# A change to a kernel

A Trainium2 kernel in Tile. Each change is traced through the code before it is run; then its result is given, and at the end why.

## The kernel

This version passes the check below.

~~~python
from contextlib import ExitStack
import concourse.bass as bass
import concourse.tile as tile
from concourse import mybir
from concourse.masks import make_identity
from concourse._compat import with_exitstack
F32 = mybir.dt.float32
U32 = mybir.dt.uint32
AF = mybir.ActivationFunctionType
ALU = mybir.AluOpType
AX = mybir.AxisListType
P = 128
EPS = 1e-5
C_MK, C_MV, C_MR, C_W, C_U, C_B1, C_B3, C_S1, C_S3, C_END = 0, 2, 4, 6, 8, 10, 26, 42, 46, 50
@with_exitstack
def kernel_body(
    ctx: ExitStack,
    tc: tile.TileContext,
    x: bass.AP,
    wa: bass.AP,
    cols: bass.AP,
    gw: bass.AP,
    gb: bass.AP,
    w1: bass.AP,
    w3: bass.AP,
    w2: bass.AP,
    b2: bass.AP,
    ws1: bass.AP,
    ws3: bass.AP,
    ws2: bass.AP,
    out: bass.AP,
):
    nc = tc.nc
    B, T, C = x.shape
    E = w1.shape[0]
    F = w1.shape[3]
    FS = ws1.shape[2]
    NT, NC, NF, NS = T // P, C // P, F // P, FS // P
    H = C // 4
    PSUM = bass.MemoryType.PSUM
    const = ctx.enter_context(tc.tile_pool(name="const", bufs=1))
    xp = ctx.enter_context(tc.tile_pool(name="xp", bufs=2))
    wk = ctx.enter_context(tc.tile_pool(name="wk", bufs=2))
    sm = ctx.enter_context(tc.tile_pool(name="sm", bufs=2))
    ps_h = ctx.enter_context(tc.tile_pool(name="ps_h", bufs=2, space=PSUM))
    ps_y = ctx.enter_context(tc.tile_pool(name="ps_y", bufs=2, space=PSUM))
    ps_a = ctx.enter_context(tc.tile_pool(name="ps_a", bufs=2, space=PSUM))
    def rows(a):
        return a.rearrange("(t p) c -> p t c", p=P)
    def load_x(b):
        t = xp.tile([P, NT, C], F32, tag="x", name=f"x{b}", bufs=3)
        nc.sync.dma_start(out=t, in_=rows(x[b]))
        return t
    x_next = load_x(0)
    colt = const.tile([P, C_END], F32, tag="cols", name="colt")
    nc.scalar.dma_start(out=colt, in_=cols)
    wat = []
    for i in range(4):
        t = const.tile([P, NC, C], F32, tag=f"wa{i}", name=f"wa{i}")
        nc.scalar.dma_start(out=t, in_=wa[i])
        wat.append(t)
    wkT, wvT, wrT, woT = wat
    ident = const.tile([P, P], F32, tag="ident", name="ident")
    make_identity(nc, ident)
    eps = const.tile([P, 1], F32, tag="eps", name="eps")
    nc.vector.memset(eps, EPS)
    iota = const.tile([P, NT, E], F32, tag="iota", name="iota")
    iota_u = const.tile([P, NT, E], U32, tag="iota_u", name="iota_u")
    nc.gpsimd.iota(iota_u, pattern=[[0, NT], [1, E]], base=0, channel_multiplier=0)
    nc.vector.tensor_copy(iota, iota_u)
    gwt = const.tile([P, NC, E], F32, tag="gw", name="gwt")
    nc.gpsimd.dma_start(out=gwt, in_=gw)
    gbt = const.tile([P, E], F32, tag="gb", name="gbt")
    nc.gpsimd.dma_start(out=gbt, in_=gb.to_broadcast([P, E]))
    b2t = const.tile([P, C], F32, tag="b2", name="b2t")
    nc.vector.memset(b2t, 0.0)
    nc.gpsimd.dma_start(out=b2t[: E + 1, :], in_=b2)
    ws1t = const.tile([P, NC, FS], F32, tag="ws1", name="ws1t")
    ws3t = const.tile([P, NC, FS], F32, tag="ws3", name="ws3t")
    ws2t = const.tile([P, NS, C], F32, tag="ws2", name="ws2t")
    for t, src in ((ws1t, ws1), (ws3t, ws3), (ws2t, ws2)):
        nc.gpsimd.dma_start(out=t, in_=src)
    w1t, w3t, w2t = [], [], []
    for e in range(E):
        for held, src, k, n, tag in ((w1t, w1, NC, F, "w1"), (w3t, w3, NC, F, "w3"), (w2t, w2, NF, C, "w2")):
            t = const.tile([P, k, n], F32, tag=f"{tag}_{e}", name=f"{tag}_{e}")
            nc.sync.dma_start(out=t, in_=src[e])
            held.append(t)
    ew = const.tile([P, NC], F32, tag="ew", name="ew")
    nc.scalar.activation(ew, colt[:, C_W : C_W + NC], AF.Exp, scale=1.0 / T)
    u = const.tile([P, NC], F32, tag="u", name="u")
    nc.vector.tensor_scalar(u, colt[:, C_U : C_U + NC], 1.0 / T, None, ALU.mult)
    for w, c in ((wkT, C_MK), (wvT, C_MV), (wrT, C_MR)):
        m = colt[:, c + 1 : c + 2]
        f = sm.tile([P, 1], F32, tag="fac", name=f"fac{c}")
        nc.vector.tensor_scalar(f, m, -1.0, 1.0, ALU.mult, ALU.add)
        nc.vector.tensor_add(f, f, m)
        nc.vector.tensor_scalar(w[:, 1, :], w[:, 1, :], f, None, ALU.mult)
    def stats(srcs, what):
        st = sm.tile([P, NT, 6], F32, tag=f"st_{what[0]}", name=f"st_{what}")
        mv = sm.tile([P, NT, 2], F32, tag=f"mv_{what[0]}", name=f"mv_{what}")
        rs = sm.tile([P, NT], F32, tag=f"rs_{what[0]}", name=f"rs_{what}")
        for t in range(NT):
            nc.vector.bn_stats(st[:, t, :], srcs[t])
            nc.vector.bn_aggr(mv[:, t, :], st[:, t, :])
        nc.scalar.activation(rs, mv[:, :, 1], AF.Sqrt, bias=eps)
        nc.vector.reciprocal(rs, rs)
        return mv, rs
    def normalise(dst, src, mv, rs, t):
        nc.vector.tensor_scalar(dst, src, mv[:, t, 0:1], rs[:, t : t + 1], ALU.subtract, ALU.mult)
    def transposed(src, c, name):
        p = ps_a.tile([P, T], F32, tag="a", name=name)
        for t in range(NT):
            nc.tensor.transpose(p[:, t * P : (t + 1) * P], src[:, t, c * P : (c + 1) * P], ident)
        return p
    def attention(b, xt, res):
        mv, rs = stats([xt[:, t, :] for t in range(NT)], f"a{b}")
        xn = wk.tile([P, NT, C], F32, tag="xn", bufs=1, name=f"xn{b}")
        for t in range(NT):
            normalise(xn[:, t, :], xt[:, t, :], mv, rs, t)
        yield
        x0 = wk.tile([P, T], F32, tag="x0", bufs=1, name=f"x0_{b}")
        x1 = wk.tile([P, T], F32, tag="x1", name=f"x1_{b}")
        nc.scalar.copy(x0, transposed(xn, 0, f"pt0_{b}"))
        nc.vector.tensor_copy(x1, transposed(xn, 1, f"pt1_{b}"))
        xx = wk.tile([P, T], F32, tag="xx", bufs=1, name=f"xx{b}")
        nc.gpsimd.memset(xx[:H, 0:1], 0.0)
        nc.gpsimd.memset(xx[H:P, T - 1 : T], 0.0)
        nc.vector.tensor_copy(xx[:H, 1:T], x0[:H, 0 : T - 1])
        nc.vector.tensor_copy(xx[H:P, 0 : T - 1], x0[H:P, 1:T])
        d = wk.tile([P, T], F32, tag="d", bufs=1, name=f"d{b}")
        nc.gpsimd.tensor_tensor(d, x0, xx, ALU.subtract)
        mixed = {}
        for n, c in (("r", C_MR), ("k", C_MK), ("v", C_MV)):
            m = wk.tile([P, T], F32, tag=f"m{n}", bufs=1, name=f"m{n}{b}")
            nc.vector.scalar_tensor_tensor(m, d, colt[:, c : c + 1], xx, ALU.mult, ALU.add)
            mixed[n] = m
        yield
        g = wk.tile([P, NC, T], F32, tag="g", name=f"g{b}")
        def project(w, n, o):
            p = ps_a.tile([P, T], F32, tag="a", name=f"p{n}{b}_{o}")
            for c, r in enumerate((mixed[n], x1)):
                nc.tensor.matmul(p, w[:, c, o * P : (o + 1) * P], r, start=(c == 0), stop=(c == NC - 1))
            return p
        sr = wk.tile([P, NC, T], F32, tag="sr", bufs=1, name=f"sr{b}")
        for o in range(NC):
            nc.scalar.activation(sr[:, o, :], project(wrT, "r", o), AF.Sigmoid)
        yield
        for o in range(NC):
            def work(n):
                return wk.tile([P, T], F32, tag=n, name=f"{n}{b}_{o}")
            ek, eku = work("ek"), work("eku")
            pk = project(wkT, "k", o)
            nc.scalar.activation(ek, pk, AF.Exp)
            nc.scalar.activation(eku, pk, AF.Exp, bias=u[:, o : o + 1])
            pv = project(wvT, "v", o)
            ekv, ev = work("ekv"), work("ev")
            nc.vector.tensor_mul(ekv, ek, pv)
            nc.vector.tensor_mul(ev, eku, pv)
            sa, sb = work("sa"), work("sb")
            decay = ew[:, o : o + 1].to_broadcast([P, T - 1])
            for s, src in ((sa, ekv), (sb, ek)):
                nc.gpsimd.memset(s[:, 0:1], 0.0)
                nc.vector.tensor_tensor_scan(s[:, 1:T], decay, src[:, 0 : T - 1], 0.0, ALU.mult, ALU.add)
            nc.gpsimd.tensor_tensor(sa, sa, ev, ALU.add)
            nc.gpsimd.tensor_tensor(sb, sb, eku, ALU.add)
            nc.gpsimd.tensor_tensor(sa, sa, sr[:, o, :], ALU.mult)
            nc.vector.reciprocal(sb, sb)
            nc.vector.tensor_mul(g[:, o, :], sa, sb)
            yield
        py = []
        for j in range(NT // 2):
            p = ps_a.tile([P, 2, C], F32, tag="a", name=f"po{b}_{j}")
            for i in range(2):
                t = 2 * j + i
                for c in range(NC):
                    nc.tensor.matmul(
                        p[:, i, :], g[:, c, t * P : (t + 1) * P], woT[:, c, :], start=(c == 0), stop=(c == NC - 1)
                    )
                py.append(p[:, i, :])
        mv, rs = stats(py, f"b{b}")
        x2 = xp.tile([P, NT, C], F32, tag="x2", name=f"x2_{b}")
        for t in range(NT):
            normalise(x2[:, t, :], py[t], mv, rs, t)
        nc.gpsimd.tensor_tensor(x2, x2, xt, ALU.add)
        mv, rs = stats([x2[:, t, :] for t in range(NT)], f"c{b}")
        xn2 = wk.tile([P, NT, C], F32, tag="xn2", bufs=1, name=f"xn2_{b}")
        for t in range(NT):
            normalise(xn2[:, t, :], x2[:, t, :], mv, rs, t)
        yield
        xT = wk.tile([P, NC, T], F32, tag="xT", name=f"xT{b}")
        nc.scalar.copy(xT[:, 0, :], transposed(xn2, 0, f"pu0_{b}"))
        nc.vector.tensor_copy(xT[:, 1, :], transposed(xn2, 1, f"pu1_{b}"))
        yield
        pg = ps_a.tile([P, NT, E], F32, tag="a", name=f"pg{b}")
        for t in range(NT):
            for c in range(NC):
                nc.tensor.matmul(
                    pg[:, t, :], xT[:, c, t * P : (t + 1) * P], gwt[:, c, :], start=(c == 0), stop=(c == NC - 1)
                )
        def small(n, k=E, dt=F32):
            return sm.tile([P, NT, k], dt, tag=n, name=f"{n}{b}")
        sc, mx, tot = small("sc"), small("mx", 1), small("tot", 1)
        for t in range(NT):
            nc.vector.tensor_add(sc[:, t, :], gbt, pg[:, t, :])
        nc.vector.tensor_reduce(mx, sc, AX.X, ALU.max)
        nc.vector.tensor_sub(sc, sc, mx.to_broadcast([P, NT, E]))
        nc.scalar.activation(sc, sc, AF.Exp)
        nc.vector.tensor_reduce(tot, sc, AX.X, ALU.add)
        nc.vector.reciprocal(tot, tot)
        nc.vector.tensor_mul(sc, sc, tot.to_broadcast([P, NT, E]))
        top, idx, idf = small("top", 8), small("idx", 8, U32), small("idf", 8)
        for t in range(NT):
            nc.vector.max(top[:, t, :], sc[:, t, :])
            nc.vector.max_index(idx[:, t, :], top[:, t, :], sc[:, t, :])
        nc.vector.tensor_copy(idf, idx)
        gate = sm.tile([P, NT, P], F32, tag="gate", name=f"gate{b}")
        nc.gpsimd.memset(gate, 0.0)
        nc.gpsimd.memset(gate[:, :, E : E + 1], 1.0)
        one, two = small("one"), small("two")
        for k, h in ((0, one), (1, two)):
            nc.vector.tensor_tensor(h, iota, idf[:, :, k : k + 1].to_broadcast([P, NT, E]), ALU.is_equal)
            nc.vector.tensor_mul(h, h, top[:, :, k : k + 1].to_broadcast([P, NT, E]))
        nc.vector.tensor_add(gate[:, :, 0:E], one, two)
        yield
        gT = wk.tile([P, T], F32, tag="gT", name=f"gT{b}")
        nc.scalar.copy(gT, transposed(gate, 0, f"pgt{b}"))
        res.update(x2=x2, xT=xT, gate=gate, gT=gT)
    def hidden(xT, wa_, wb_, ca, cb, n, tag, name, bufs):
        h = wk.tile([P, n, T], F32, tag=tag, name=name, bufs=bufs)
        for f in range(n):
            pa = ps_h.tile([P, T], F32, tag="h1", name=f"{name}_pa{f}")
            pb = ps_h.tile([P, T], F32, tag="h3", name=f"{name}_pb{f}")
            for p, w in ((pa, wa_), (pb, wb_)):
                for c in range(NC):
                    nc.tensor.matmul(
                        p, w[:, c, f * P : (f + 1) * P], xT[:, c, :], start=(c == 0), stop=(c == NC - 1)
                    )
            s = wk.tile([P, T], F32, tag="silu", name=f"{name}_s{f}", bufs=3)
            nc.scalar.activation(s, pa, AF.Silu, bias=colt[:, ca + f : ca + f + 1])
            nc.vector.scalar_tensor_tensor(h[:, f, :], pb, colt[:, cb + f : cb + f + 1], s, ALU.add, ALU.mult)
        return h
    def experts(b, held, side):
        x2, xT, gate, gT = held["x2"], held["xT"], held["gate"], held["gT"]
        acc = xp.tile([P, NT, C], F32, tag="acc", name=f"acc{b}")
        def outputs(h, w, n, e):
            for j in range(NT // 2):
                p = ps_y.tile([P, 2, C], F32, tag="y", name=f"py{b}_{e}_{j}")
                for i in range(2):
                    t = 2 * j + i
                    tok = slice(t * P, (t + 1) * P)
                    for f in range(n):
                        nc.tensor.matmul(
                            p[:, i, :], h[:, f, tok], w[:, f, :], start=(f == 0), stop=(f == n - 1 and e >= 0)
                        )
                    if e < 0:
                        nc.tensor.matmul(p[:, i, :], gT[:, tok], b2t, start=False, stop=True)
                if e < 0:
                    nc.scalar.copy(acc[:, 2 * j : 2 * j + 2, :], p)
                    continue
                for i in range(2):
                    t = 2 * j + i
                    nc.vector.scalar_tensor_tensor(
                        acc[:, t, :], p[:, i, :], gate[:, t, e : e + 1], acc[:, t, :], ALU.mult, ALU.add
                    )
        hs = hidden(xT, ws1t, ws3t, C_S1, C_S3, NS, "hs", f"hs{b}", 1)
        last = (hs, ws2t, NS, -1)
        next(side, None)
        for e in range(E):
            h = hidden(xT, w1t[e], w3t[e], C_B1 + NF * e, C_B3 + NF * e, NF, "he", f"h{b}_{e}", 2)
            outputs(*last)
            last = (h, w2t[e], NF, e)
            next(side, None)
        for _ in side:
            pass
        outputs(*last)
        mv, rs = stats([acc[:, t, :] for t in range(NT)], f"d{b}")
        for t in range(NT):
            normalise(acc[:, t, :], acc[:, t, :], mv, rs, t)
        nc.gpsimd.tensor_tensor(acc, acc, x2, ALU.add)
        nc.sync.dma_start(out=rows(out[b]), in_=acc)
    held = {}
    for _ in attention(0, x_next, held):
        pass
    x_next = load_x(1) if B > 1 else None
    for b in range(B):
        following = {}
        side = attention(b + 1, x_next, following) if b + 1 < B else iter(())
        if b + 2 < B:
            x_next = load_x(b + 2)
        experts(b, held, side)
        held = following
def kernel(**inputs):
    import numpy as np
    import concourse.bacc as bacc
    from concourse.bass_utils import run_bass_kernel_spmd
    a = {n: np.asarray(v) for n, v in inputs.items()}
    at = {n[len("L0_attn_") :]: v for n, v in a.items() if n.startswith("L0_attn_")}
    ff = {n[len("L0_ffn_") :]: v for n, v in a.items() if n.startswith("L0_ffn_")}
    def stationary(w):
        w = np.swapaxes(w, -1, -2)
        w = w.reshape(*w.shape[:-2], w.shape[-2] // P, P, w.shape[-1])
        return np.ascontiguousarray(np.swapaxes(w, -3, -2))
    def columns(v):
        return v.reshape(-1, P).T
    arrays = {
        "x": np.ascontiguousarray(at["x"]),
        "wa": np.stack([stationary(at[n]) for n in ("Wk", "Wv", "Wr", "Wo")]),
        "cols": np.ascontiguousarray(
            np.concatenate(
                [
                    columns(v)
                    for v in (
                        at["mix_k"], at["mix_v"], at["mix_r"], at["spatial_decay"], at["spatial_first"],
                        ff["b1"], ff["b3"], ff["bs1"], ff["bs3"],
                    )
                ],
                axis=1,
            )
        ),
        "gw": stationary(ff["gate_w"]),
        "gb": ff["gate_b"].reshape(1, -1),
        "w1": stationary(ff["w1"]),
        "w3": stationary(ff["w3"]),
        "w2": stationary(ff["w2"]),
        "b2": np.concatenate([ff["b2"], ff["bs2"][None]], axis=0),
        "ws1": stationary(ff["ws1"]),
        "ws3": stationary(ff["ws3"]),
        "ws2": stationary(ff["ws2"]),
    }
    nc = bacc.Bacc("TRN2", target_bir_lowering=False, num_devices=1)
    args = [
        nc.dram_tensor(f"in_{n}", v.shape, mybir.dt.from_np(v.dtype), kind="ExternalInput").ap()
        for n, v in arrays.items()
    ]
    args.append(nc.dram_tensor("out", at["x"].shape, F32, kind="ExternalOutput").ap())
    with tile.TileContext(nc) as tc:
        kernel_body(tc, *args)
    r = run_bass_kernel_spmd(nc, [{f"in_{n}": v for n, v in arrays.items()}], core_ids=[0])
    return r.results[0]["out"]
~~~

## The check

Each version is built for the chip and then run in the instruction-level simulator with its race detector on. The run must end, and the outputs must be finite and agree with the reference within bounds. A version can fail by a data race, a semaphore race, a deadlock, NaN or inf, wrong values, a read of memory that it has not written, or a refusal by the build. The simulator fills memory that was never written with NaN and refuses most reads of bytes that still belong to an earlier tile. Tile gives a tile its slot at its first write; tiles of one tag take their slots in the order in which the code first writes them, while other ready work may be reordered; a deadlock over slots is found when the kernel is built.

## Change 1, to the kernel above

~~~diff
--- before.py
+++ after.py
@@ -11,7 +11,9 @@
 AX = mybir.AxisListType
 P = 128
 EPS = 1e-5
-C_MK, C_MV, C_MR, C_W, C_U, C_B1, C_B3, C_S1, C_S3, C_END = 0, 2, 4, 6, 8, 10, 26, 42, 46, 50
+BS = 256
+R_EXP, R_TOK, R_END, RW = 256, 257, 258, 272
+C_MK, C_MV, C_MR, C_W, C_U, C_S1, C_S3, C_END = 0, 2, 4, 6, 8, 10, 14, 18
 @with_exitstack
 def kernel_body(
     ctx: ExitStack,
@@ -21,10 +23,8 @@
     cols: bass.AP,
     gw: bass.AP,
     gb: bass.AP,
-    w1: bass.AP,
-    w3: bass.AP,
-    w2: bass.AP,
-    b2: bass.AP,
+    we: bass.AP,
+    bs2: bass.AP,
     ws1: bass.AP,
     ws3: bass.AP,
     ws2: bass.AP,
@@ -32,16 +32,29 @@
 ):
     nc = tc.nc
     B, T, C = x.shape
-    E = w1.shape[0]
-    F = w1.shape[3]
+    E, _, WE = we.shape
     FS = ws1.shape[2]
-    NT, NC, NF, NS = T // P, C // P, F // P, FS // P
+    NT, NC, NS = T // P, C // P, FS // P
+    F = (WE - C) // (2 * NC + C // P)
+    F = 256
+    NF = F // P
+    O_W1, O_W3, O_W2 = 0, NC * F, 2 * NC * F
+    O_B2 = O_W2 + NF * C
+    O_B1 = O_B2 + C
+    O_B3 = O_B1 + NF
+    assert O_B3 + NF == WE
     H = C // 4
+    N = B * T
+    full = [max(0, -((E * (BS - 1) - 2 * T * (b + 1)) // BS)) for b in range(B)]
+    NB = (2 * N - E) // BS + E
     PSUM = bass.MemoryType.PSUM
+    DRAM = bass.MemoryType.DRAM
     const = ctx.enter_context(tc.tile_pool(name="const", bufs=1))
     xp = ctx.enter_context(tc.tile_pool(name="xp", bufs=2))
     wk = ctx.enter_context(tc.tile_pool(name="wk", bufs=2))
     sm = ctx.enter_context(tc.tile_pool(name="sm", bufs=2))
+    wp = ctx.enter_context(tc.tile_pool(name="wp", bufs=3))
+    dram = ctx.enter_context(tc.tile_pool(name="dram", bufs=1, space=DRAM))
     ps_h = ctx.enter_context(tc.tile_pool(name="ps_h", bufs=2, space=PSUM))
     ps_y = ctx.enter_context(tc.tile_pool(name="ps_y", bufs=2, space=PSUM))
     ps_a = ctx.enter_context(tc.tile_pool(name="ps_a", bufs=2, space=PSUM))
@@ -51,6 +64,22 @@
         t = xp.tile([P, NT, C], F32, tag="x", name=f"x{b}", bufs=3)
         nc.sync.dma_start(out=t, in_=rows(x[b]))
         return t
+    LAST = NB - full[B - 2]
+    STRETCH = N + BS
+    NR = E * STRETCH + LAST * BS
+    xbuf = dram.tile([NR, RW], F32, tag="xbuf", name="xbuf")
+    ybuf = dram.tile([2 * N, C], F32, tag="ybuf", name="ybuf")
+    AFTER = mybir.DependencyInfo(mybir.DependencyClass.Sync, mybir.DependencyReason.DATA)
+    stored = {"x": [], "y": []}
+    def store(what, ins):
+        tc.declare_no_dep(ins.ins, group=f"{what}_stores", reason="rows of their own")
+        tc.declare_no_dep(ins.ins, group=f"{what}_loads", reason="rows of their own")
+        tc.add_to_no_dep_group(f"{what}_stores", ins.ins)
+        stored[what].append(ins.ins.name)
+    def load(what, ins, names):
+        tc.add_to_no_dep_group(f"{what}_loads", ins.ins)
+        for n in names:
+            tc.add_manual_dep(ins.ins, n, AFTER, reason="the rows that it reads")
     x_next = load_x(0)
     colt = const.tile([P, C_END], F32, tag="cols", name="colt")
     nc.scalar.dma_start(out=colt, in_=cols)
@@ -62,30 +91,42 @@
     wkT, wvT, wrT, woT = wat
     ident = const.tile([P, P], F32, tag="ident", name="ident")
     make_identity(nc, ident)
+    ones = const.tile([P, P], F32, tag="ones", name="ones")
+    nc.vector.memset(ones, 1.0)
+    before = const.tile([P, P], F32, tag="before", name="before")
+    nc.gpsimd.affine_select(
+        before, ones, pattern=[[1, P]], compare_op=ALU.is_gt, fill=0.0, base=0, channel_multiplier=-1
+    )
     eps = const.tile([P, 1], F32, tag="eps", name="eps")
     nc.vector.memset(eps, EPS)
-    iota = const.tile([P, NT, E], F32, tag="iota", name="iota")
-    iota_u = const.tile([P, NT, E], U32, tag="iota_u", name="iota_u")
-    nc.gpsimd.iota(iota_u, pattern=[[0, NT], [1, E]], base=0, channel_multiplier=0)
-    nc.vector.tensor_copy(iota, iota_u)
+    def counted(shape, pattern, name, by_partition=0):
+        u = wk.tile(shape, U32, tag="silu", name=f"{name}_u", bufs=3)
+        nc.gpsimd.iota(u, pattern=pattern, base=0, channel_multiplier=by_partition)
+        f = const.tile(shape, F32, tag=name, name=name)
+        nc.vector.tensor_copy(f, u)
+        return f
+    iota = counted([P, NT, 2, E], [[0, 2 * NT], [1, E]], "iota")
+    slot = counted([P, LAST, E], [[1, LAST], [0, E]], "slot")
+    carry = counted([P, E], [[STRETCH, E]], "carry")
+    first = counted([P, E], [[STRETCH, E]], "first")
+    rest = const.tile([P, E], F32, tag="rest", name="rest")
+    nc.vector.memset(rest, 0.0)
+    lane = counted([P, 2], [[P, 2]], "lane", 1)
+    token = counted([P, NT], [[2 * P, NT]], "token", 2)
+    blank = const.tile([P, RW], F32, tag="blank", name="blank")
+    nc.vector.memset(blank, 0.0)
+    nc.vector.tensor_scalar(blank[:, R_TOK : R_TOK + 1], token[:, 0:1], float(2 * N), None, ALU.add)
     gwt = const.tile([P, NC, E], F32, tag="gw", name="gwt")
     nc.gpsimd.dma_start(out=gwt, in_=gw)
     gbt = const.tile([P, E], F32, tag="gb", name="gbt")
     nc.gpsimd.dma_start(out=gbt, in_=gb.to_broadcast([P, E]))
-    b2t = const.tile([P, C], F32, tag="b2", name="b2t")
-    nc.vector.memset(b2t, 0.0)
-    nc.gpsimd.dma_start(out=b2t[: E + 1, :], in_=b2)
+    bs2t = const.tile([P, C], F32, tag="bs2", name="bs2t")
+    nc.gpsimd.dma_start(out=bs2t, in_=bs2.to_broadcast([P, C]))
     ws1t = const.tile([P, NC, FS], F32, tag="ws1", name="ws1t")
     ws3t = const.tile([P, NC, FS], F32, tag="ws3", name="ws3t")
     ws2t = const.tile([P, NS, C], F32, tag="ws2", name="ws2t")
     for t, src in ((ws1t, ws1), (ws3t, ws3), (ws2t, ws2)):
-        nc.gpsimd.dma_start(out=t, in_=src)
-    w1t, w3t, w2t = [], [], []
-    for e in range(E):
-        for held, src, k, n, tag in ((w1t, w1, NC, F, "w1"), (w3t, w3, NC, F, "w3"), (w2t, w2, NF, C, "w2")):
-            t = const.tile([P, k, n], F32, tag=f"{tag}_{e}", name=f"{tag}_{e}")
-            nc.sync.dma_start(out=t, in_=src[e])
-            held.append(t)
+        nc.sync.dma_start(out=t, in_=src)
     ew = const.tile([P, NC], F32, tag="ew", name="ew")
     nc.scalar.activation(ew, colt[:, C_W : C_W + NC], AF.Exp, scale=1.0 / T)
     u = const.tile([P, NC], F32, tag="u", name="u")
@@ -96,6 +137,9 @@
         nc.vector.tensor_scalar(f, m, -1.0, 1.0, ALU.mult, ALU.add)
         nc.vector.tensor_add(f, f, m)
         nc.vector.tensor_scalar(w[:, 1, :], w[:, 1, :], f, None, ALU.mult)
+    gate = const.tile([P, B, NT, 2], F32, tag="gate", name="gate")
+    x2s = dram.tile([B, P, NT * C], F32, tag="x2s", name="x2s")
+    zs = dram.tile([B, P, NT * C], F32, tag="zs", name="zs")
     def stats(srcs, what):
         st = sm.tile([P, NT, 6], F32, tag=f"st_{what[0]}", name=f"st_{what}")
         mv = sm.tile([P, NT, 2], F32, tag=f"mv_{what[0]}", name=f"mv_{what}")
@@ -113,7 +157,9 @@
         for t in range(NT):
             nc.tensor.transpose(p[:, t * P : (t + 1) * P], src[:, t, c * P : (c + 1) * P], ident)
         return p
-    def attention(b, xt, res):
+    xTs = {}
+    selected = {}
+    def attention(b, xt):
         mv, rs = stats([xt[:, t, :] for t in range(NT)], f"a{b}")
         xn = wk.tile([P, NT, C], F32, tag="xn", bufs=1, name=f"xn{b}")
         for t in range(NT):
@@ -122,7 +168,7 @@
         x0 = wk.tile([P, T], F32, tag="x0", bufs=1, name=f"x0_{b}")
         x1 = wk.tile([P, T], F32, tag="x1", name=f"x1_{b}")
         nc.scalar.copy(x0, transposed(xn, 0, f"pt0_{b}"))
-        nc.vector.tensor_copy(x1, transposed(xn, 1, f"pt1_{b}"))
+        nc.scalar.copy(x1, transposed(xn, 1, f"pt1_{b}"))
         xx = wk.tile([P, T], F32, tag="xx", bufs=1, name=f"xx{b}")
         nc.gpsimd.memset(xx[:H, 0:1], 0.0)
         nc.gpsimd.memset(xx[H:P, T - 1 : T], 0.0)
@@ -183,14 +229,17 @@
         for t in range(NT):
             normalise(x2[:, t, :], py[t], mv, rs, t)
         nc.gpsimd.tensor_tensor(x2, x2, xt, ALU.add)
+        nc.sync.dma_start(out=x2s[b], in_=x2.rearrange("p t c -> p (t c)"))
         mv, rs = stats([x2[:, t, :] for t in range(NT)], f"c{b}")
-        xn2 = wk.tile([P, NT, C], F32, tag="xn2", bufs=1, name=f"xn2_{b}")
-        for t in range(NT):
-            normalise(xn2[:, t, :], x2[:, t, :], mv, rs, t)
+        xn2 = wk.tile([P, NT, RW], F32, tag="xn2", bufs=2, name=f"xn2_{b}")
+        nc.gpsimd.memset(xn2[:, :, C:], 0.0)
+        for t in range(NT):
+            normalise(xn2[:, t, 0:C], x2[:, t, :], mv, rs, t)
         yield
-        xT = wk.tile([P, NC, T], F32, tag="xT", name=f"xT{b}")
+        xT = wk.tile([P, NC, T], F32, tag="xT", name=f"xT{b}", bufs=8)
         nc.scalar.copy(xT[:, 0, :], transposed(xn2, 0, f"pu0_{b}"))
-        nc.vector.tensor_copy(xT[:, 1, :], transposed(xn2, 1, f"pu1_{b}"))
+        nc.scalar.copy(xT[:, 1, :], transposed(xn2, 1, f"pu1_{b}"))
+        xTs[b] = xT
         yield
         pg = ps_a.tile([P, NT, E], F32, tag="a", name=f"pg{b}")
         for t in range(NT):
@@ -201,95 +250,301 @@
         def small(n, k=E, dt=F32):
             return sm.tile([P, NT, k], dt, tag=n, name=f"{n}{b}")
         sc, mx, tot = small("sc"), small("mx", 1), small("tot", 1)
-        for t in range(NT):
-            nc.vector.tensor_add(sc[:, t, :], gbt, pg[:, t, :])
+        nc.vector.tensor_tensor(sc, pg, gbt[:, None, :].to_broadcast([P, NT, E]), ALU.add)
         nc.vector.tensor_reduce(mx, sc, AX.X, ALU.max)
         nc.vector.tensor_sub(sc, sc, mx.to_broadcast([P, NT, E]))
         nc.scalar.activation(sc, sc, AF.Exp)
         nc.vector.tensor_reduce(tot, sc, AX.X, ALU.add)
         nc.vector.reciprocal(tot, tot)
         nc.vector.tensor_mul(sc, sc, tot.to_broadcast([P, NT, E]))
-        top, idx, idf = small("top", 8), small("idx", 8, U32), small("idf", 8)
+        top, idx, idf = small("top", 8), small("idx", 8, U32), small("idf", 2)
         for t in range(NT):
             nc.vector.max(top[:, t, :], sc[:, t, :])
             nc.vector.max_index(idx[:, t, :], top[:, t, :], sc[:, t, :])
-        nc.vector.tensor_copy(idf, idx)
-        gate = sm.tile([P, NT, P], F32, tag="gate", name=f"gate{b}")
-        nc.gpsimd.memset(gate, 0.0)
-        nc.gpsimd.memset(gate[:, :, E : E + 1], 1.0)
-        one, two = small("one"), small("two")
-        for k, h in ((0, one), (1, two)):
-            nc.vector.tensor_tensor(h, iota, idf[:, :, k : k + 1].to_broadcast([P, NT, E]), ALU.is_equal)
-            nc.vector.tensor_mul(h, h, top[:, :, k : k + 1].to_broadcast([P, NT, E]))
-        nc.vector.tensor_add(gate[:, :, 0:E], one, two)
+        nc.vector.tensor_copy(idf, idx[:, :, 0:2])
+        nc.vector.tensor_copy(gate[:, b], top[:, :, 0:2])
+        nc.vector.tensor_copy(xn2[:, :, R_EXP : R_EXP + 1], idx[:, :, 0:1])
+        nc.vector.tensor_scalar(xn2[:, :, R_TOK], token, float(2 * T * b), None, ALU.add)
         yield
-        gT = wk.tile([P, T], F32, tag="gT", name=f"gT{b}")
-        nc.scalar.copy(gT, transposed(gate, 0, f"pgt{b}"))
-        res.update(x2=x2, xT=xT, gate=gate, gT=gT)
-    def hidden(xT, wa_, wb_, ca, cb, n, tag, name, bufs):
-        h = wk.tile([P, n, T], F32, tag=tag, name=name, bufs=bufs)
-        for f in range(n):
-            pa = ps_h.tile([P, T], F32, tag="h1", name=f"{name}_pa{f}")
-            pb = ps_h.tile([P, T], F32, tag="h3", name=f"{name}_pb{f}")
-            for p, w in ((pa, wa_), (pb, wb_)):
+        hot = sm.tile([P, NT, 2, E], F32, tag="hot", name=f"hot{b}")
+        nc.vector.tensor_tensor(hot, iota, idf[:, :, :, None].to_broadcast([P, NT, 2, E]), ALU.is_equal)
+        both, row = small("both"), small("row")
+        nc.vector.tensor_add(both, hot[:, :, 0, :], hot[:, :, 1, :])
+        mine = sm.tile([P, E], F32, tag="mine", name=f"mine{b}")
+        nc.vector.tensor_reduce(mine, both.rearrange("p t e -> p e t"), AX.X, ALU.add)
+        pc = ps_a.tile([P, 2, E], F32, tag="a", name=f"pc{b}")
+        nc.tensor.matmul(pc[:, 0, :], before, mine, start=True, stop=True)
+        nc.tensor.matmul(pc[:, 1, :], ones, mine, start=True, stop=True)
+        nc.vector.tensor_add(row[:, 0, :], carry, pc[:, 0, :])
+        for t in range(NT - 1):
+            nc.vector.tensor_add(row[:, t + 1, :], row[:, t, :], both[:, t, :])
+        nc.vector.tensor_add(carry, carry, pc[:, 1, :])
+        nc.vector.tensor_add(rest, rest, pc[:, 1, :])
+        nc.vector.tensor_mul(hot, hot, row[:, :, None, :].to_broadcast([P, NT, 2, E]))
+        pos = small("pos", 2)
+        nc.vector.tensor_reduce(pos, hot, AX.X, ALU.add)
+        place = small("place", 2, U32)
+        nc.vector.tensor_copy(place, pos)
+        for t in range(NT):
+            for k in range(2):
+                i = nc.gpsimd.indirect_dma_start(
+                    out=xbuf[:, :],
+                    out_offset=bass.IndirectOffsetOnAxis(ap=place[:, t, k : k + 1], axis=0),
+                    in_=xn2[:, t, :],
+                    in_offset=None,
+                )
+                store("x", i)
+        yield
+        select(b)
+    def select(b):
+        last = b == B - 1
+        S = NB - full[b - 1] if last else full[b] - (full[b - 1] if b else 0)
+        if S == 0:
+            return
+        def tiny(n, shape=(P, E), dt=F32):
+            return sm.tile(list(shape), dt, tag=f"sel_{n}_{shape[1]}", name=f"sel_{n}{b}")
+        nbu, nb, C_, Cx, low = tiny("nbu", dt=U32), tiny("nb"), tiny("c"), tiny("cx"), tiny("low", (P, E + 1))
+        if last:
+            nc.vector.tensor_scalar(nb, rest, float(BS - 1), None, ALU.add)
+            nc.vector.tensor_copy(nbu, nb)
+        else:
+            nc.vector.tensor_copy(nbu, rest)
+        nc.vector.tensor_scalar(nbu, nbu, 8, None, ALU.logical_shift_right)
+        nc.vector.tensor_copy(nb, nbu)
+        nc.vector.tensor_tensor_scan(C_, ones[:, 0:E], nb, 0.0, ALU.mult, ALU.add)
+        nc.vector.tensor_sub(Cx, C_, nb)
+        bb = tiny("bb")
+        nc.vector.scalar_tensor_tensor(bb, Cx, -float(BS), first, ALU.mult, ALU.add)
+        ge, gx = tiny("ge", (P, S, E)), tiny("gx", (P, S, E))
+        def over(a):
+            return a[:, None, :].to_broadcast([P, S, E])
+        nc.vector.tensor_tensor(ge, over(C_), slot[:, 0:S, :], ALU.is_le)
+        nc.vector.tensor_tensor(gx, over(Cx), slot[:, 0:S, :], ALU.is_le)
+        nc.vector.tensor_sub(gx, gx, ge)
+        nc.vector.tensor_mul(gx, gx, over(bb))
+        at = tiny("at", (P, S, 2))
+        nc.vector.tensor_reduce(at[:, :, 0:1], gx, AX.X, ALU.add)
+        nc.vector.scalar_tensor_tensor(
+            at[:, :, 0:1], slot[:, 0:S, 0:1], float(BS), at[:, :, 0:1], ALU.mult, ALU.add
+        )
+        if last:
+            nc.vector.scalar_tensor_tensor(
+                at[:, :, 0:1], ge[:, :, E - 1 : E], float(E * STRETCH), at[:, :, 0:1], ALU.mult, ALU.add
+            )
+        nc.vector.tensor_reduce(at[:, :, 1:2], ge[:, :, 0 : E - 1], AX.X, ALU.add)
+        atu = tiny("atu", (P, S, 2), U32)
+        nc.vector.tensor_copy(atu, at)
+        if not last:
+            nc.vector.memset(low[:, 0:1], 0.0)
+            nc.vector.tensor_scalar(low[:, 1:], C_, float(S), None, ALU.min)
+            nc.vector.tensor_sub(nb, low[:, 1:], low[:, 0:E])
+            nc.vector.scalar_tensor_tensor(first, nb, float(BS), first, ALU.mult, ALU.add)
+            nc.vector.scalar_tensor_tensor(rest, nb, -float(BS), rest, ALU.mult, ALU.add)
+        if last:
+            pad = tiny("pad", (P, E, 2))
+            padu = tiny("padu", (P, E, 2), U32)
+            nc.vector.tensor_tensor(
+                pad, carry[:, :, None].to_broadcast([P, E, 2]), lane[:, None, :].to_broadcast([P, E, 2]), ALU.add
+            )
+            nc.vector.tensor_copy(padu, pad)
+            for e in range(E):
+                for i in range(2):
+                    j = nc.gpsimd.indirect_dma_start(
+                        out=xbuf[:, :],
+                        out_offset=bass.IndirectOffsetOnAxis(ap=padu[:, e, i : i + 1], axis=0),
+                        in_=blank[:, :],
+                        in_offset=None,
+                    )
+                    store("x", j)
+        selected[b] = (at, atu, S, stored["x"])
+        stored["x"] = []
+    def block_load(atu, s, q, names):
+        row = nc.sync.value_load(atu[0:1, s, 0:1], min_val=0, max_val=NR - BS)
+        e = nc.sync.value_load(atu[0:1, s, 1:2], min_val=0, max_val=E - 1)
+        w = wp.tile([P, WE], F32, tag="we", name=f"we{q}")
+        nc.sync.dma_start(out=w, in_=we[bass.ds(e, 1)].rearrange("o p w -> (o p) w"))
+        xg = wp.tile([P, 2, R_END], F32, tag="xg", name=f"xg{q}")
+        load("x", nc.sync.dma_start(out=xg, in_=rows(xbuf[bass.ds(row, BS), 0:R_END])), names)
+        return w, xg
+    def block_turn(q, xg):
+        p = ps_a.tile([P, NC, BS], F32, tag="a", name=f"px{q}")
+        for c in range(NC):
+            for t in range(2):
+                nc.tensor.transpose(p[:, c, t * P : (t + 1) * P], xg[:, t, c * P : (c + 1) * P], ident)
+        xgT = wp.tile([P, NC, BS], F32, tag="xgT", name=f"xgT{q}", bufs=2)
+        nc.scalar.copy(xgT, p)
+        return xgT
+    def block_hidden(q, w, xgT):
+        h = wp.tile([P, NF, BS], F32, tag="he", name=f"he{q}", bufs=2)
+        pa = ps_h.tile([P, NF, BS], F32, tag="h1", name=f"pa{q}")
+        pb = ps_h.tile([P, NF, BS], F32, tag="h3", name=f"pb{q}")
+        s = wk.tile([P, NF, BS], F32, tag="silu", name=f"sil{q}", bufs=3)
+        for p, o in ((pa, O_W1), (pb, O_W3)):
+            for f in range(NF):
+                for c in range(NC):
+                    k = o + c * F + f * P
+                    nc.tensor.matmul(p[:, f, :], w[:, k : k + P], xgT[:, c, :], start=(c == 0), stop=(c == NC - 1))
+        for f in range(NF):
+            nc.scalar.activation(s[:, f, :], pa[:, f, :], AF.Silu, bias=w[:, O_B1 + f : O_B1 + f + 1])
+        for f in range(NF):
+            nc.vector.scalar_tensor_tensor(
+                h[:, f, :], pb[:, f, :], w[:, O_B3 + f : O_B3 + f + 1], s[:, f, :], ALU.add, ALU.mult
+            )
+        return h
+    def block_out(q, w, xg, h, e):
+        p = ps_y.tile([P, 2, C], F32, tag="y", name=f"pq{q}")
+        for t in range(2):
+            for f in range(NF):
+                k = O_W2 + f * C
+                nc.tensor.matmul(
+                    p[:, t, :], h[:, f, t * P : (t + 1) * P], w[:, k : k + C], start=(f == 0), stop=(f == NF - 1)
+                )
+        y = wp.tile([P, 2, C], F32, tag="ye", name=f"ye{q}", bufs=2)
+        nc.vector.tensor_tensor(y, p, w[:, None, O_B2 : O_B2 + C].to_broadcast([P, 2, C]), ALU.add)
+        to = wp.tile([P, 2, 1], U32, tag="to", name=f"to{q}")
+        nc.vector.scalar_tensor_tensor(
+            to, xg[:, :, R_EXP : R_EXP + 1], e, xg[:, :, R_TOK : R_TOK + 1], ALU.is_equal, ALU.add
+        )
+        for t in range(2):
+            i = nc.gpsimd.indirect_dma_start(
+                out=ybuf[:, :],
+                out_offset=bass.IndirectOffsetOnAxis(ap=to[:, t, :], axis=0),
+                in_=y[:, t, :],
+                in_offset=None,
+                bounds_check=2 * N - 1,
+                oob_is_err=False,
+            )
+            store("y", i)
+    pipe = []
+    def push(item):
+        pipe.insert(0, item)
+        if pipe[0] is not None:
+            b, s, q = pipe[0]
+            at, atu, _, names = selected[b]
+            w, xg = block_load(atu, s, q, names)
+            pipe[0] = dict(q=q, w=w, xg=xg, e=at[:, s, 1:2])
+        if len(pipe) > 2 and pipe[2] is not None:
+            i = pipe[2]
+            i["xgT"] = block_turn(i["q"], i["xg"])
+        if len(pipe) > 3 and pipe[3] is not None:
+            i = pipe[3]
+            i["h"] = block_hidden(i["q"], i["w"], i["xgT"])
+        if len(pipe) > 4:
+            i = pipe.pop()
+            if i is not None:
+                block_out(i["q"], i["w"], i["xg"], i["h"], i["e"])
+    def shared(b):
+        xT = xTs.pop(b)
+        h = wk.tile([P, NS, T], F32, tag="hs", name=f"hs{b}", bufs=1)
+        for f in range(NS):
+            pa = ps_h.tile([P, T], F32, tag="h1", name=f"hs{b}_pa{f}")
+            pb = ps_h.tile([P, T], F32, tag="h3", name=f"hs{b}_pb{f}")
+            for p, w in ((pa, ws1t), (pb, ws3t)):
                 for c in range(NC):
                     nc.tensor.matmul(
                         p, w[:, c, f * P : (f + 1) * P], xT[:, c, :], start=(c == 0), stop=(c == NC - 1)
                     )
-            s = wk.tile([P, T], F32, tag="silu", name=f"{name}_s{f}", bufs=3)
-            nc.scalar.activation(s, pa, AF.Silu, bias=colt[:, ca + f : ca + f + 1])
-            nc.vector.scalar_tensor_tensor(h[:, f, :], pb, colt[:, cb + f : cb + f + 1], s, ALU.add, ALU.mult)
-        return h
-    def experts(b, held, side):
-        x2, xT, gate, gT = held["x2"], held["xT"], held["gate"], held["gT"]
-        acc = xp.tile([P, NT, C], F32, tag="acc", name=f"acc{b}")
-        def outputs(h, w, n, e):
-            for j in range(NT // 2):
-                p = ps_y.tile([P, 2, C], F32, tag="y", name=f"py{b}_{e}_{j}")
-                for i in range(2):
-                    t = 2 * j + i
-                    tok = slice(t * P, (t + 1) * P)
-                    for f in range(n):
-                        nc.tensor.matmul(
-                            p[:, i, :], h[:, f, tok], w[:, f, :], start=(f == 0), stop=(f == n - 1 and e >= 0)
-                        )
-                    if e < 0:
-                        nc.tensor.matmul(p[:, i, :], gT[:, tok], b2t, start=False, stop=True)
-                if e < 0:
-                    nc.scalar.copy(acc[:, 2 * j : 2 * j + 2, :], p)
-                    continue
-                for i in range(2):
-                    t = 2 * j + i
+            s = wk.tile([P, T], F32, tag="silu", name=f"hs{b}_s{f}", bufs=3)
+            nc.scalar.activation(s, pa, AF.Silu, bias=colt[:, C_S1 + f : C_S1 + f + 1])
+            nc.vector.scalar_tensor_tensor(h[:, f, :], pb, colt[:, C_S3 + f : C_S3 + f + 1], s, ALU.add, ALU.mult)
+            yield
+        z = xp.tile([P, NT, C], F32, tag="z", name=f"z{b}", bufs=1)
+        for j in range(NT // 2):
+            p = ps_y.tile([P, 2, C], F32, tag="y", name=f"pz{b}_{j}")
+            for i in range(2):
+                t = 2 * j + i
+                for f in range(NS):
+                    nc.tensor.matmul(
+                        p[:, i, :], h[:, f, t * P : (t + 1) * P], ws2t[:, f, :], start=(f == 0), stop=(f == NS - 1)
+                    )
+            nc.vector.tensor_tensor(
+                z[:, 2 * j : 2 * j + 2, :], p, bs2t[:, None, :].to_broadcast([P, 2, C]), ALU.add
+            )
+            yield
+        nc.sync.dma_start(out=zs[b], in_=z.rearrange("p t c -> p (t c)"))
+    def combine(b):
+        acc = xp.tile([P, NT, C], F32, tag="x", name=f"acc{b}", bufs=3)
+        nc.sync.dma_start(out=acc.rearrange("p t c -> p (t c)"), in_=zs[b])
+        x2 = xp.tile([P, NT, C], F32, tag="x2", name=f"x2r{b}")
+        nc.sync.dma_start(out=x2.rearrange("p t c -> p (t c)"), in_=x2s[b])
+        mine = ybuf[2 * T * b : 2 * T * (b + 1), :].rearrange("(t p k) c -> p t k c", p=P, k=2)
+        for j in range(NT // 2):
+            ys = wk.tile([P, 2, 2, C], F32, tag="xT", name=f"ys{b}_{j}", bufs=8)
+            load("y", nc.sync.dma_start(out=ys, in_=mine[:, 2 * j : 2 * j + 2]), stored["y"])
+            for i in range(2):
+                t = 2 * j + i
+                for k in range(2):
                     nc.vector.scalar_tensor_tensor(
-                        acc[:, t, :], p[:, i, :], gate[:, t, e : e + 1], acc[:, t, :], ALU.mult, ALU.add
+                        acc[:, t, :], ys[:, i, 1 - k, :], gate[:, b, t, k : k + 1], acc[:, t, :], ALU.mult, ALU.add
                     )
-        hs = hidden(xT, ws1t, ws3t, C_S1, C_S3, NS, "hs", f"hs{b}", 1)
-        last = (hs, ws2t, NS, -1)
-        next(side, None)
-        for e in range(E):
-            h = hidden(xT, w1t[e], w3t[e], C_B1 + NF * e, C_B3 + NF * e, NF, "he", f"h{b}_{e}", 2)
-            outputs(*last)
-            last = (h, w2t[e], NF, e)
-            next(side, None)
-        for _ in side:
-            pass
-        outputs(*last)
         mv, rs = stats([acc[:, t, :] for t in range(NT)], f"d{b}")
         for t in range(NT):
             normalise(acc[:, t, :], acc[:, t, :], mv, rs, t)
         nc.gpsimd.tensor_tensor(acc, acc, x2, ALU.add)
         nc.sync.dma_start(out=rows(out[b]), in_=acc)
-    held = {}
-    for _ in attention(0, x_next, held):
-        pass
-    x_next = load_x(1) if B > 1 else None
+    shares = list(range(B))
+    asked = []
+    count = 0
+    left = 7
+    def steps_of(gen):
+        for _ in gen:
+            yield
+    def mixed_with(side, main):
+        main = list(main)
+        done = 0
+        total = 10
+        for i, step in enumerate(main):
+            step()
+            while side is not None and done < (i + 1) * total / len(main):
+                if next(side, "end") == "end":
+                    side = None
+                done += 1
+        if side is not None:
+            for _ in side:
+                pass
+    def shared_steps(b):
+        g = shared(b)
+        return [lambda: next(g, None) for _ in range(NS + NT // 2 + 1)]
     for b in range(B):
-        following = {}
-        side = attention(b + 1, x_next, following) if b + 1 < B else iter(())
-        if b + 2 < B:
-            x_next = load_x(b + 2)
-        experts(b, held, side)
-        held = following
+        if b == B // 2:
+            i = nc.sync.dma_start(
+                out=rows(xbuf[E * STRETCH :, :]), in_=blank[:, None, :].to_broadcast([P, 2 * LAST, RW])
+            )
+            store("x", i)
+        x_now, x_next = x_next, (load_x(b + 1) if b + 1 < B else None)
+        main = []
+        take = asked
+        asked = []
+        mine = [lambda i=i: push(i) for i in take]
+        if b in (1, 2) or (b > 2 and b % 2 == 0 and len(shares) > left):
+            sh = shared_steps(shares.pop(0))
+        else:
+            sh = []
+        n = max(len(mine), 1)
+        per = -(-len(sh) // n) if sh else 0
+        while mine or sh:
+            if mine:
+                main.append(mine.pop(0))
+            main += sh[:per]
+            sh = sh[per:]
+        mixed_with(attention(b, x_now), main)
+        if b in selected:
+            for s in range(selected[b][2]):
+                asked.append((b, s, count))
+                count += 1
+    assert count == NB
+    while len(shares) > left - 1:
+        for s in shared_steps(shares.pop(0)):
+            s()
+    for i in asked:
+        push(i)
+    for _ in range(4):
+        push(None)
+    for b in range(B):
+        if b % 2 == 0 and shares:
+            for s in shared_steps(shares.pop(0)):
+                s()
+        combine(b)
 def kernel(**inputs):
     import numpy as np
     import concourse.bacc as bacc
@@ -303,6 +558,9 @@
         return np.ascontiguousarray(np.swapaxes(w, -3, -2))
     def columns(v):
         return v.reshape(-1, P).T
+    def rows_of(v):
+        return np.swapaxes(v.reshape(v.shape[0], -1, P), 1, 2)
+    E = ff["w1"].shape[0]
     arrays = {
         "x": np.ascontiguousarray(at["x"]),
         "wa": np.stack([stationary(at[n]) for n in ("Wk", "Wv", "Wr", "Wo")]),
@@ -312,7 +570,7 @@
                     columns(v)
                     for v in (
                         at["mix_k"], at["mix_v"], at["mix_r"], at["spatial_decay"], at["spatial_first"],
-                        ff["b1"], ff["b3"], ff["bs1"], ff["bs3"],
+                        ff["bs1"], ff["bs3"],
                     )
                 ],
                 axis=1,
@@ -320,10 +578,20 @@
         ),
         "gw": stationary(ff["gate_w"]),
         "gb": ff["gate_b"].reshape(1, -1),
-        "w1": stationary(ff["w1"]),
-        "w3": stationary(ff["w3"]),
-        "w2": stationary(ff["w2"]),
-        "b2": np.concatenate([ff["b2"], ff["bs2"][None]], axis=0),
+        "we": np.ascontiguousarray(
+            np.concatenate(
+                [
+                    stationary(ff["w1"]).reshape(E, P, -1),
+                    stationary(ff["w3"]).reshape(E, P, -1),
+                    stationary(ff["w2"]).reshape(E, P, -1),
+                    np.broadcast_to(ff["b2"][:, None, :], (E, P, ff["b2"].shape[1])),
+                    rows_of(ff["b1"]),
+                    rows_of(ff["b3"]),
+                ],
+                axis=2,
+            )
+        ),
+        "bs2": ff["bs2"].reshape(1, -1),
         "ws1": stationary(ff["ws1"]),
         "ws3": stationary(ff["ws3"]),
         "ws2": stationary(ff["ws2"]),
~~~

### Trace

1. Hunk by hunk.
- Constants: `BS = 256`, `RW = 272`, and `cols` shrinks to 18 columns.
- Signature: `we` and `bs2` replace four operands. New are `full`, `NB`, pools `wp` and `dram`, DRAM tiles `xbuf`, `ybuf`, `x2s`, `zs`, and helpers `store`, which calls `tc.declare_no_dep` and records the store's name, and `load`, which adds manual dependencies on the recorded stores.
- Constants in SBUF: `ones`, `before`, `iota`, `slot`, `carry`, `first`, `rest`, `lane`, `token`, `blank`, `gate`.
- Attention: `xn2` widens to 272, `xT` has 8 slots, and tokens scatter to `xbuf`.
- New functions: `select`, the block pipeline, `shared`, `combine` and the driver. The host packs `we`.

2. Shapes. The old columns give C=256, NC=2, E*NF=16 and NS=4. With `F = 256`, NF=2 and E=8. `[P, T]` in one bank and pairs of `t` fit T=512, NT=4. B is not printed. WE = 512+512+512+256+2+2 = 1796. `O_B2`=1536, `O_B1`=1792, `O_B3`=1794, and 1794+2 satisfies `assert O_B3 + NF == WE`. The host concatenation has the same order.

3. Does B fit the driver? With B=8, shares go 8, 7 (b=1), 6 (b=2), and the end pops at b=0,2,4,6 leave two unprocessed. With B=16, shares are 15, 14, 13, 12, 11, 10, 9, 8 through b=14, then two more go after the loop, and 10..15 are popped at b=0,2,...,10. `combine(10)` then follows `shared(10)` and `combine(15)` follows all. `bufs=8` and `left = 7` fit 16, so 16 is taken; this is an inference.

4. Slots of `xT` at B=16. Unshared tiles grow by one every two iterations: {2,3} after b=3, {8..14} after b=14, {8..15} after b=15. That is exactly 8. `ys` takes the same tag later, when 8, 9 and 10 have been freed by shared work traced earlier. No tile waits on a later one.

5. Block counts. E*(BS-1)=2040. `full` is 0 for b=0, -(-8//256)=1 for b=1, 5 for b=2, then 4 more each; `full[14]`=53. NB = 16376//256+8 = 71, so LAST=18. Summed S is 1+4*13+18=71, which meets `assert count == NB`.

6. Scatter positions. `before` keeps i-p>0, so its matmul counts earlier partitions; `row[:, t + 1, :]` adds earlier tiles of the same partition. Positions inside a stretch are therefore unique. Two finished single-matmul groups share the `pc` bank; the second start clears bits, not data, as the Trainium skill's PSUM page says.

7. Does `select` choose valid rows? For slot s, `gx - ge` is one-hot where Cx<=s<C. Then `at0` = first_e + 256(s-Cx_e), and `at1` counts C_e<=s over the first seven experts, at most 7. Middle batches consume min(C, S) through `low`; the guaranteed total covers S. In the last batch, surplus slots reach E*STRETCH+256*s, at most NR-256. Those rows were filled from `blank` at b=8. Partial blocks end within 255 rows of the count, covered by pads at `carry`+0..255; STRETCH=N+256 keeps them inside. Every row read has been written in columns 0..257.

8. Ordering of `xbuf`. `stored["x"] = []` clears the list at each `select`, so a last-batch load names only batch 15 and the pads. Who orders it after the scatter of batch 2? All `xg` loads issue on `nc.sync`, in tag order, and batch 2's loads waited there for batch 2's scatters. The skill's DMA page says any semaphore wait happens on the issuing sequencer before dispatch, so later loads issue after that wait. `select(0)` returns before clearing, so batch 0 is in batch 1's list. The b=8 fill is in `selected[8]`. The order holds without relying on DMA completion order.

9. Unordered stores: scatters, pads and fill touch disjoint rows, and a loaded row is never rewritten.

10. Pipeline depth against `wp` bufs=3. Load k is traced at push k, while `block_out` of k-3 comes at push k+1. So `we(k)` must wait for work traced later. Is that a cycle? `block_out(k-3)` needs `he(k-3)`, `xgT(k-3)`, `w(k-3)` and PSUM slots in tag order; predecessors are earlier blocks, attention and shared work, none reading `w(k)`. Slots are granted at first write and other ready work may pass, so the load is only delayed. `xgT`, `he` and `ye` with 2 slots are freed by readers traced earlier. Registers from hoisted `value_load`s in the final 18 pushes are a residual risk; the printed code does not show their limit.

11. Lifetime of `at`. The tag includes S, so b=2..14 share `sel_at_4` with 2 slots. Items of b=2 are pushes 2..5, popped at pushes 6..9, all in iteration 4. In `mixed_with`, the tenth `next`, which runs `select(4)`, comes after the last main step. `at(2)` has all readers traced by then.

12. Destination rows. `to` = (first choice equals e) + 2*token, so first choice lands at the odd row; `ys[:, i, 1 - k, :]` with `gate` k matches. Blank rows give at least 2N and are skipped by `bounds_check=2 * N - 1`. Each `ybuf` row is written once, and `ys` loads depend on all of `stored["y"]`. The bias sits in y before the gate, as the gated `b2` did.

13. SBUF bytes, 32-byte padded: const 25920; xp 12288+8192+4096=24576; wk 113152 (`xT` 32768, six work tags 24576, `xn2` 8704, rest 47104); sm 8064; wp 21600+6240+4096+4096+4096+96=40224. The sum is 211936 against about 208 KiB. It fits by about 1 KiB, so a hidden allocation is a risk. PSUM is 4+2+2=8 banks.

14. Operands. GpSimd touches no PSUM. `sc`, `y` and `z` each take one PSUM input. The shift works on U32 with immediate 8; the scalar `e` is F32 [P,1]. `iota` writes a 4-D tile with two pattern dims, equal in element count; the builder's view of that is not printed.

15. Weighing. No fault is certain. The riskiest access is the `xg` load of rows scattered in earlier batches, closed by the in-order `nc.sync` issue after `tc.add_manual_dep(ins.ins, n, AFTER, ...)` of earlier loads. Next come the narrow SBUF margin and the pipeline deeper than its slots. The forecast is a pass.

Verdict before the run: it passes the check (chance of passing: 73 in 100).

### Result

The version passed the check. It also gave the right result on a Trainium2 chip.

## Why change 1 passed

A near version produced NaN or inf:

~~~text
NonfiniteError: xbuf_81 has 54272 nan elements, 82.8125%
~~~

From that version to this one (the hunks that bear on the fault; 11 others are left out):

~~~diff
--- before.py
+++ after.py
@@ -65,7 +66,19 @@
         return t
     LAST = NB - full[B - 2]
-    NR = E * N + LAST * BS
-    xbuf = dram.tile([NR, C], F32, tag="xbuf", name="xbuf")
-    ybuf = dram.tile([NR, C], F32, tag="ybuf", name="ybuf")
+    STRETCH = N + BS
+    NR = E * STRETCH + LAST * BS
+    xbuf = dram.tile([NR, RW], F32, tag="xbuf", name="xbuf")
+    ybuf = dram.tile([2 * N, C], F32, tag="ybuf", name="ybuf")
+    AFTER = mybir.DependencyInfo(mybir.DependencyClass.Sync, mybir.DependencyReason.DATA)
+    stored = {"x": [], "y": []}
+    def store(what, ins):
+        tc.declare_no_dep(ins.ins, group=f"{what}_stores", reason="rows of their own")
+        tc.declare_no_dep(ins.ins, group=f"{what}_loads", reason="rows of their own")
+        tc.add_to_no_dep_group(f"{what}_stores", ins.ins)
+        stored[what].append(ins.ins.name)
+    def load(what, ins, names):
+        tc.add_to_no_dep_group(f"{what}_loads", ins.ins)
+        for n in names:
+            tc.add_manual_dep(ins.ins, n, AFTER, reason="the rows that it reads")
     x_next = load_x(0)
     colt = const.tile([P, C_END], F32, tag="cols", name="colt")
@@ -95,8 +108,13 @@
     iota = counted([P, NT, 2, E], [[0, 2 * NT], [1, E]], "iota")
     slot = counted([P, LAST, E], [[1, LAST], [0, E]], "slot")
-    carry = counted([P, E], [[N, E]], "carry")
-    first = counted([P, E], [[N, E]], "first")
+    carry = counted([P, E], [[STRETCH, E]], "carry")
+    first = counted([P, E], [[STRETCH, E]], "first")
     rest = const.tile([P, E], F32, tag="rest", name="rest")
     nc.vector.memset(rest, 0.0)
+    lane = counted([P, 2], [[P, 2]], "lane", 1)
+    token = counted([P, NT], [[2 * P, NT]], "token", 2)
+    blank = const.tile([P, RW], F32, tag="blank", name="blank")
+    nc.vector.memset(blank, 0.0)
+    nc.vector.tensor_scalar(blank[:, R_TOK : R_TOK + 1], token[:, 0:1], float(2 * N), None, ALU.add)
     gwt = const.tile([P, NC, E], F32, tag="gw", name="gwt")
     nc.gpsimd.dma_start(out=gwt, in_=gw)
@@ -308,5 +330,5 @@
         if last:
             nc.vector.scalar_tensor_tensor(
-                at[:, :, 0:1], ge[:, :, E - 1 : E], float(E * N), at[:, :, 0:1], ALU.mult, ALU.add
+                at[:, :, 0:1], ge[:, :, E - 1 : E], float(E * STRETCH), at[:, :, 0:1], ALU.mult, ALU.add
             )
         nc.vector.tensor_reduce(at[:, :, 1:2], ge[:, :, 0 : E - 1], AX.X, ALU.add)
@@ -319,13 +341,30 @@
             nc.vector.scalar_tensor_tensor(first, nb, float(BS), first, ALU.mult, ALU.add)
             nc.vector.scalar_tensor_tensor(rest, nb, -float(BS), rest, ALU.mult, ALU.add)
-        selected[b] = (atu, S)
-    def block_load(atu, s, q):
+        if last:
+            pad = tiny("pad", (P, E, 2))
+            padu = tiny("padu", (P, E, 2), U32)
+            nc.vector.tensor_tensor(
+                pad, carry[:, :, None].to_broadcast([P, E, 2]), lane[:, None, :].to_broadcast([P, E, 2]), ALU.add
+            )
+            nc.vector.tensor_copy(padu, pad)
+            for e in range(E):
+                for i in range(2):
+                    j = nc.gpsimd.indirect_dma_start(
+                        out=xbuf[:, :],
+                        out_offset=bass.IndirectOffsetOnAxis(ap=padu[:, e, i : i + 1], axis=0),
+                        in_=blank[:, :],
+                        in_offset=None,
+                    )
+                    store("x", j)
+        selected[b] = (at, atu, S, stored["x"])
+        stored["x"] = []
+    def block_load(atu, s, q, names):
         row = nc.sync.value_load(atu[0:1, s, 0:1], min_val=0, max_val=NR - BS)
         e = nc.sync.value_load(atu[0:1, s, 1:2], min_val=0, max_val=E - 1)
         w = wp.tile([P, WE], F32, tag="we", name=f"we{q}")
         nc.sync.dma_start(out=w, in_=we[bass.ds(e, 1)].rearrange("o p w -> (o p) w"))
-        xg = wp.tile([P, 2, C], F32, tag="xg", name=f"xg{q}")
-        nc.sync.dma_start(out=xg, in_=rows(xbuf[bass.ds(row, BS), :]))
-        return row, w, xg
+        xg = wp.tile([P, 2, R_END], F32, tag="xg", name=f"xg{q}")
+        load("x", nc.sync.dma_start(out=xg, in_=rows(xbuf[bass.ds(row, BS), 0:R_END])), names)
+        return w, xg
     def block_turn(q, xg):
         p = ps_a.tile([P, NC, BS], F32, tag="a", name=f"px{q}")
@@ -363,5 +402,18 @@
         y = wp.tile([P, 2, C], F32, tag="ye", name=f"ye{q}", bufs=2)
         nc.vector.tensor_tensor(y, p, w[:, None, O_B2 : O_B2 + C].to_broadcast([P, 2, C]), ALU.add)
-        nc.sync.dma_start(out=rows(ybuf[bass.ds(row, BS), :]), in_=y)
+        to = wp.tile([P, 2, 1], U32, tag="to", name=f"to{q}")
+        nc.vector.scalar_tensor_tensor(
+            to, xg[:, :, R_EXP : R_EXP + 1], e, xg[:, :, R_TOK : R_TOK + 1], ALU.is_equal, ALU.add
+        )
+        for t in range(2):
+            i = nc.gpsimd.indirect_dma_start(
+                out=ybuf[:, :],
+                out_offset=bass.IndirectOffsetOnAxis(ap=to[:, t, :], axis=0),
+                in_=y[:, t, :],
+                in_offset=None,
+                bounds_check=2 * N - 1,
+                oob_is_err=False,
+            )
+            store("y", i)
     pipe = []
     def push(item):
@@ -458,4 +507,9 @@
         return [lambda: next(g, None) for _ in range(NS + NT // 2 + 1)]
     for b in range(B):
+        if b == B // 2:
+            i = nc.sync.dma_start(
+                out=rows(xbuf[E * STRETCH :, :]), in_=blank[:, None, :].to_broadcast([P, 2 * LAST, RW])
+            )
+            store("x", i)
         x_now, x_next = x_next, (load_x(b + 1) if b + 1 < B else None)
         main = []
~~~

Routed rows fill each expert's stretch only up to its count, but every block loads a fixed `BS` = 256 rows. The weakest place is therefore the last, partial block of an expert, and the unused blocks after it.

The near version read such rows as they stood. Its message gives 54272 NaN as 82.8125%, so the access covers 65536 elements: 256 rows of its 256 columns. That makes 212 rows never written and 44 written, which fits a partial block. The message names only `xbuf`, so which expert it was is not shown. An entirely unused block would have shown 100%.

The passing version writes those rows. In the last `select`, `pad` adds `lane` to `carry`, and two scatters of `blank` per expert cover 256 rows past the count. `STRETCH = N + BS` keeps them out of the next expert's rows. The DMA to `xbuf[E * STRETCH :, :]` fills the unused blocks. `store` and `load` tie the last loads to the pads through `tc.add_manual_dep`. A blank row's token is at least 2N, so `bounds_check=2 * N - 1` drops its result.

The deciding rule, that the simulator fills memory that was never written with NaN, comes from the check's text; the missing writes come from the code.

The trace in hindsight. Step 7 decided it: it closes both partial and surplus blocks with the `blank` writes.

Step 11 says select(4) "comes after the last main step". In iteration 4 `main` has 11 entries, four pushes and seven shared steps. After the tenth, 10*10/11 = 9.09 exceeds 9, so the tenth `next` runs there, before the last shared step. The last push is that tenth entry, so the readers of `at(2)` are still traced first.

B=16 in step 3 is an inference, since the shape is not printed. The SBUF sum of 211936 recounts correctly. The pass settles the doubts about space, registers and the `iota` pattern for the build, and about the pipeline's slots for this run.

To carry over. When a change replaces dense work by fixed-size blocks over a scratch buffer filled by data-dependent scatters, find what writes the rows of partial and unused blocks, and that their loads depend on it.
